# A change to a kernel

A Trainium2 kernel in raw Bass. Each change is traced through the code before it is run; then its result is given, and at the end why.

## The inputs

From the reference program:

~~~python
kernel_name = 'mk_adj_preln_d4_adj_r2_574c8e'
~~~

The reference program's inputs, by name, type and shape:

~~~text
x: float32 [4096, 128]
adj: float32 [4096, 4096]
L0_gnn_W: float32 [128, 128]
L0_gnn_a: float32 [64]
L1_gnn_W_self: float32 [128, 128]
L1_gnn_W_neigh: float32 [128, 128]
L2_gnn_W_msg: float32 [128, 128]
L2_gnn_b_msg: float32 [128]
L2_gnn_W_ih: float32 [384, 128]
L2_gnn_W_hh: float32 [384, 128]
L2_gnn_b_ih: float32 [384]
L2_gnn_b_hh: float32 [384]
L3_gnn_embed: float32 [128, 128]
L3_gnn_layer: float32 [256, 128]
L3_gnn_embed_bias: float32 [128]
L3_gnn_layer_bias: float32 [128]
~~~

## The kernel

This version passes the check below. Parts that the changes do not touch are left out, as marked.

~~~python
import concourse.bass as bass
from concourse import mybir
from contextlib import ExitStack
P = 128
N = 4096
D = 128
NT = N // P
TG = 4
NG = NT // TG
GW = TG * P
HEADS = 4
HD = D // HEADS
SPLIT = 1024.0
EPS_LN = 1e-5
EPS_BALL = 1e-7
MAX_TANH = 1.0 - 1e-6
SERIES_BELOW = 0.25
WIDE_SPREAD = 8.0
PIECE_T = NT // 2
PIECE = PIECE_T * P
NPIECE = 2 * NT
NBUF = 3
DVE_PART = PIECE // 2
ONE_FP8 = float(0x38)
PIECES_STATS, PIECES_PROJ, PIECES_SPLIT, PIECES_MAIN = 1, 1, 1, 5
PIECES_WEIGHTS = 2
FIRST_SPLIT = NG * (PIECES_STATS + PIECES_PROJ) + PIECES_WEIGHTS
FIRST_MAIN = FIRST_SPLIT + NG * PIECES_SPLIT
HI = D + HEADS + 1
LO = D + HEADS
OPW = HI + LO
CHUNKS = N // GW
TURNS_START, TURNS_ROWS, TURNS_MASK, TURNS_LOGITS, TURNS_OUT, TURNS_OPERAND = 3, 11, 3, 3, 4, 7
TURNS_HEAD = 4 + TURNS_LOGITS * CHUNKS + 5 + TURNS_OUT * CHUNKS + 1
TURNS_TILE = TURNS_MASK * CHUNKS + HEADS * TURNS_HEAD
TURN_ROWS = TURNS_START
TURN_ATTEND = TURN_ROWS + TURNS_ROWS * NT
TURN_OPERAND = TURN_ATTEND + TURNS_TILE * NT
TURN_END = TURN_OPERAND + TURNS_OPERAND * NT
MASKED = 1e9
M_SELF, M_NEIGH, M_MSG, M_HR, M_HZ, M_HN, M_EMB, M_TOP, M_BOT = range(9)
NM = 9
M_IH = NM
N_RAW = (NM + 3) * D
R_EMB, R_LAY = 0, D
R_COL = 2 * D
N_ROWS = R_COL + 8
W_TOP = 4096.0
def build_graph_stack(nc, x_rows, adj_pieces, proj, consts0, matrices, vectors, p1_rows, out_rows):
    fp32, fp16, u8, u32 = mybir.dt.float32, mybir.dt.float16, mybir.dt.uint8, mybir.dt.uint32
    fp8 = mybir.dt.float8e4
    ALU = mybir.AluOpType
    ACT = mybir.ActivationFunctionType
    AX = mybir.AxisListType
    import math
    SCALE = 1.0 / math.sqrt(HD)
    with ExitStack() as ctx:
        def sb(name, shape, dt):
            return ctx.enter_context(nc.sbuf_tensor(name, shape, dt))
        def sem(name):
            return ctx.enter_context(nc.semaphore(name))
        adj = sb("adj", [P, NT, NT, P], u8)
        x = sb("x", [P, NT, D], fp32)
        hs_a = sb("hs_a", [P, NT, 2, D], fp16)
        region_op = sb("region_op", [P, NT * OPW], fp16)
        region_st = sb("region_st", [P, NBUF * PIECE], fp32)
        ident = sb("ident", [P, D], fp32)
        ident16 = sb("ident16", [P, D], fp16)
        rowbuf = sb("rowbuf", [P, TG * HI], fp32)
# ... lines 70 to 83 left out
        E0 = 3 * D + 3 * HEADS
        xn_early = early[:, E0:E0 + 2 * GW].rearrange("p (b t d) -> p b t d", b=2, t=TG)
        hT_early = early[:, E0 + 2 * GW:E0 + 4 * GW].rearrange("p (b n) -> p b n", b=2)
        stage = region_st[:].rearrange("p (b n) -> p b n", b=NBUF)
        numden = rowbuf[:].rearrange("p (t c) -> p t c", c=HI)
        xn = rowbuf[:, 0:GW].rearrange("p (t d) -> p t d", d=D)
        at = [0]
        def take_words(n):
            at[0] += n
            return region_st[:, at[0] - n:at[0]]
# ... lines 94 to 98 left out
        def work():
            return take_words(GW)
        aT16, msgT, rT, zT, dT, row16, h3T16, z_rows = [work() for _ in range(8)]
        raw0 = ((NPIECE - 1) % NBUF + 1) * PIECE
        raw = region_st[:, raw0:raw0 + N_RAW].rearrange("p (m d) -> p m d", d=D)
        magnitude = region_st[:, raw0 + N_RAW:raw0 + N_RAW + NM * D].rearrange("p (m d) -> p m d", d=D)
        aT16 = aT16.bitcast(fp16).rearrange("p (a n) -> p a n", a=2)
# ... lines 106 to 115 left out
        def col4(i):
            return scr[:, 4 * i:4 * i + 4]
        def tiles(v):
            return v.rearrange("p (t d) -> p t d", d=D)
        def tile(v, t):
            return v[:, t * D:(t + 1) * D]
# ... lines 122 to 125 left out
        Z_ONLY, H_ONLY, BOTH = (0, 1), (1, 2), (0, 2)
        def pair(i, part):
            return scr[:, 4 * (i + part[0]):4 * (i + part[1])]
# ... lines 129 to 153 left out
        acc = ctx.enter_context(nc.psum_tensor("acc", [P, 8, GW], fp32))
        agg = acc[:, 0:2, :]
        bank = [acc[:, i, :] for i in range(8)]
        tr16 = bank[2].bitcast(fp16).rearrange("p (a n) -> p a n", a=2)
        S = {n: sem(n) for n in (
            "x_in", "proj_in", "c0_in", "c1_in", "c2_in", "landed", "conv_v", "conv_s",
            "consts_set", "dve_step", "act_step", "pool_step",
            "ve_ready", "rs_ready", "st_free", "wa_full", "wa_done", "xn0_ready", "tr0_full", "hT0_ready", "xp_full", "xp_read",
            "ext_ready", "extall_ready", "shift_ready", "w_ready", "whi_ready", "wlo_ready", "y_ready", "hi0_ready", "op0_ready",
# ... lines 163 to 167 left out
            "nrmh_ready", "nrme_ready", "nrmz_ready", "sqe_ready", "sqz_ready", "ln_in", "ln_out", "th_in", "th_out", "tha_in", "tha_out",
            "z_ready", "coef_ready", "zs_ready", "bhi_ready", "norms_full", "ssa_ready", "ssc_ready", "p2_full", "v_ready",
            "x4_ready", "out_done")}
        landing = [sem(f"landing{b}") for b in range(NBUF)]
        block = ctx.enter_context(nc.Block())
        def tile_of(g, t):
            return bass.ds(g * TG + t, 1)
        def group_of(g):
            return bass.ds(g * TG, TG)
        class Steps:
            def __init__(self, eng, s):
                self.eng, self.s, self.base, self.g, self.per, self.k = eng, s, 0, 0, 0, 0
            def loop(self, g, per):
                self.g, self.per, self.k = g, per, 0
            def end(self, trips):
                assert self.k == self.per, (self.k, self.per)
                self.base += trips * self.per
                self.g, self.per, self.k = 0, 0, 0
            def step(self, ins):
                ins.then_inc(self.s, 1)
                self.k += 1
                if not self.per:
                    self.base, self.k = self.base + 1, 0
            def settle(self):
                self.eng.wait_ge(self.s, self.base + self.g * self.per + self.k)
            def link(self, ins):
                self.step(ins)
                self.settle()
        @block.sync
        def _(sp):
            sp.dma_start(x[:], x_rows).then_inc(S["x_in"], 16)
            sp.dma_start(pw, proj).then_inc(S["proj_in"], 16)
            sp.dma_start(ident[:], consts0).then_inc(S["c0_in"], 16)
            for n in range(NBUF):
                sp.dma_start(stage[:, n, :], adj_pieces[n]).then_inc(landing[n], 16)
            sp.wait_ge(landing[0], 16)
            sp.sem_inc(S["landed"], 1)
            def relay_and_refill(r, n_of, b):
                nxt = (b + 1) % NBUF
                sp.wait_ge(landing[nxt], 16 * r + (32 if nxt == 0 else 16))
                sp.sem_inc(S["landed"], 1)
                sp.wait_ge(S["conv_v"], n_of + 1)
                sp.wait_ge(S["conv_s"], n_of + 1)
                sp.dma_start(stage[:, b, :], adj_pieces[bass.ds(n_of + NBUF, 1)].rearrange("a p n -> p (a n)")
                             if not isinstance(n_of, int) else adj_pieces[n_of + NBUF]).then_inc(landing[b], 16)
            rounds = (NPIECE - NBUF) // NBUF
            with sp.Fori(0, rounds) as r:
                for b in range(NBUF):
                    relay_and_refill(r, r * NBUF + b, b)
            for n in range(rounds * NBUF, NPIECE - NBUF):
                relay_and_refill(n // NBUF, n, n % NBUF)
            for n in range(NPIECE - NBUF + 1, NPIECE):
                sp.wait_ge(landing[n % NBUF], 16 * (n // NBUF + 1))
                sp.sem_inc(S["landed"], 1)
            sp.wait_ge(S["conv_v"], NPIECE - 1)
            sp.wait_ge(S["conv_s"], NPIECE - 1)
            sp.dma_start(raw.rearrange("p m d -> p (m d)"), matrices).then_inc(S["c1_in"], 16)
            sp.wait_ge(S["conv_v"], NPIECE)
            sp.wait_ge(S["conv_s"], NPIECE)
            sp.dma_start(vec, vectors).then_inc(S["c2_in"], 16)
            sp.wait_ge(S["flag_ready"], 1)
            general = sp.value_load(flag, min_val=0, max_val=1)
            with sp.If(general > 0):
                sp.wait_ge(S["c1_in"], 16)
                sp.wait_ge(S["c2_in"], 16)
                sp.dma_start(x[:], x_rows).then_inc(S["gen_in"], 16)
                sp.dma_start(gw, proj).then_inc(S["gen_in"], 16)
# ... lines 235 to 247 left out
            def fetch_p1(g):
                buf = p1_in[:, bass.ds(g % 2 * GW, GW)] if not isinstance(g, int) else p1_in[:, g % 2 * GW:(g % 2 + 1) * GW]
                sp.dma_start(tiles(buf), p1_rows[:, group_of(g), :]).then_inc(S["p1_in"], 16)
            def store(g):
                sp.wait_ge(S["x4_ready"], g + 1)
                sp.dma_start(out_rows[:, group_of(g), :], x[:, group_of(g), :]).then_inc(S["out_done"], 16)
# ... lines 254 to 264 left out
        def _(dve):
            v = nc.vector
            me = Steps(dve, S["dve_step"])
            def copy(dst, src):
                return v.tensor_scalar(dst, src, 1.0, None, ALU.mult)
            def convert(n):
                dve.wait_ge(S["landed"], n + 1)
                adj_flat = adj[:].rearrange("p i j n -> p (i j n)")
                src = region_st[:, bass.ds((n % NBUF) * PIECE, DVE_PART)]
                v.tensor_scalar(adj_flat[:, bass.ds(n * PIECE, DVE_PART)], src, ONE_FP8, None, ALU.mult).then_inc(S["conv_v"], 1)
            def anchor():
                v.memset(small[:, 50:51], 0.0)
            def statistics(g):
                anchor()
                for t in range(TG):
                    me.step(v.bn_stats(st[:, t, :], x[:, tile_of(g, t), :].rearrange("p a d -> p (a d)")))
                me.settle()
                anchor()
                for t in range(TG):
                    me.step(v.bn_aggr(mv[:, t, :], st[:, t, :]))
                me.settle()
                me.step(copy(mean[:, group_of(g)].rearrange("p (t a) -> p t a", a=1), mv[:, :, 0:1]))
                v.tensor_scalar(rs[:, group_of(g)].rearrange("p (t a) -> p t a", a=1), mv[:, :, 1:2], EPS_LN,
                                1.0 / SPLIT ** 2, ALU.add, ALU.mult).then_inc(S["ve_ready"], 1)
            def normalised(g, dst, steps=True):
                for t in range(TG):
                    last = v.tensor_scalar(dst(t), x[:, tile_of(g, t), :].rearrange("p a d -> p (a d)"),
                                           mean[:, tile_of(g, t)],
                                           rs[:, tile_of(g, t)], ALU.subtract, ALU.mult)
                    if steps and t < TG - 1:
                        me.step(last)
                return last
# ... lines 297 to 301 left out
            v.memset(small[:, 49:50], 0.0).then_inc(S["consts_set"], 1)
            dve.wait_ge(S["proj_in"], 16)
            me.step(copy(pwa[:, 0:D], pw[:, 0:D]))
            me.step(v.tensor_tensor_reduce(out=junk, in0=pw[:, D:2 * D], in1=pw[:, D:2 * D], scale=1.0, scalar=0.0,
                                           op0=ALU.mult, op1=ALU.add, accum_out=ext[:, 8:9]))
            dve.wait_ge(S["wa_full"], 1)
            copy(pwa[:, D:D + HEADS], bank[4][:, 0:HEADS]).then_inc(S["wa_done"], 1)
            dve.wait_ge(S["x_in"], 16)
            with dve.Fori(0, NG) as g:
                me.loop(g, 2 * TG + 1)
                statistics(g)
                convert(g)
            me.end(NG)
            dve.wait_ge(S["rs_ready"], NG)
            def early_rows(g):
                normalised(g, lambda t: xn_early[:, bass.ds(g % 2, 1), t, :].rearrange("p a d -> p (a d)")
                           if not isinstance(g, int) else xn_early[:, g % 2, t, :], steps=False).then_inc(S["xn0_ready"], 1)
            early_rows(0)
            with dve.Fori(1, NG) as g:
                convert(g + NG * PIECES_STATS - 1)
                dve.wait_ge(S["tr0_full"], g)
                early_rows(g)
            convert(NG * (PIECES_STATS + PIECES_PROJ) - 1)
            dve.wait_ge(S["xp_read"], NG)
            me.step(v.tensor_reduce(ext[:, 0:4], w[:].rearrange("p t h -> p h t"), AX.X, ALU.max))
            me.link(v.tensor_reduce(ext[:, 4:8], w[:].rearrange("p t h -> p h t"), AX.X, ALU.min))
            v.tensor_scalar(ext[:, 4:8], ext[:, 4:8], -1.0, None, ALU.mult).then_inc(S["ext_ready"], 1)
            convert(FIRST_SPLIT - 2)
            dve.wait_ge(S["extall_ready"], 1)
            me.link(v.tensor_tensor(rden[:, 0:4], extall[:, 0:4], extall[:, 4:8], ALU.add))
            me.link(v.tensor_reduce(wide, rden[:, 0:4], AX.X, ALU.max))
            me.link(v.tensor_scalar(wide, wide, WIDE_SPREAD / SCALE, None, ALU.is_gt))
            me.link(v.tensor_scalar(rden[:, 4:5], extall[:, 8:9], (60000.0 / SPLIT) ** 2 / D, None, ALU.is_gt))
            me.step(v.tensor_tensor(wide, wide, rden[:, 4:5], ALU.max))
            v.tensor_scalar(shift, extall[:, 0:4], -SCALE, math.log(SPLIT), ALU.mult, ALU.add).then_inc(S["shift_ready"], 1)
            convert(FIRST_SPLIT - 1)
            dve.wait_ge(S["w_ready"], HEADS)
            me.step(v.memset(op0[:, :, D + HEADS:HI], 1.0))
            dve.wait_ge(S["whi_ready"], 1)
            v.tensor_tensor(op0[:, :, HI + D:OPW], w[:], op0[:, :, D:D + HEADS], ALU.subtract).then_inc(S["wlo_ready"], 1)
            with dve.Fori(0, NG) as g:
                y = xp[:, group_of(g), :]
                yh = y.rearrange("p t (h d) -> p (t h) d", d=HD)
                wb = w[:, group_of(g), :].rearrange("p t h -> p (t h)")
                wb = wb.rearrange("p (c a) -> p c a", a=1).to_broadcast([P, TG * HEADS, HD])
                v.tensor_tensor(yh, yh, wb, ALU.mult).then_inc(S["y_ready"], 1)
                convert(g + FIRST_SPLIT)
                dve.wait_ge(S["y_ready"], g + 1)
                dve.wait_ge(S["hi0_ready"], g + 1)
                v.tensor_tensor(op0[:, group_of(g), HI:HI + D], y, op0[:, group_of(g), 0:D],
                                ALU.subtract).then_inc(S["op0_ready"], 1)
            def attend(g, n, prev):
                last = isinstance(g, int) and g == NG - 1
                for i in range(NPIECE - n if last else 3):
                    convert(n + i)
                    if i == 1 and prev is not None:
                        low_operand(prev, 0, xn, hs_a)
                if last:
                    dve.wait_ge(S["c1_in"], 16)
                    me.link(v.tensor_scalar(magnitude.bitcast(u32), raw[:, 0:NM, :].bitcast(u32), 0x7FFFFFFF, None, ALU.bitwise_and))
                    v.tensor_reduce(top, magnitude, AX.X, ALU.max).then_inc(S["top_ready"], 1)
                dve.wait_ge(S["acc_full"], (g + 1) * TG)
                sums = acc[:, bass.ds(g % 2 * TG, TG), :] if not isinstance(g, int) else acc[:, g % 2 * TG:(g % 2 + 1) * TG, :]
                me.step(v.tensor_scalar(deg[:, group_of(g)].rearrange("p (t a) -> p t a", a=1), sums[:, :, D + HEADS:HI],
                                        1.0, None, ALU.mult))
                me.link(v.tensor_scalar(rden.rearrange("p (t h) -> p t h", h=HEADS), sums[:, :, D:D + HEADS],
                                        1e-12, None, ALU.max))
                me.link(v.reciprocal(rden, rden))
                num = sums[:, :, 0:D].rearrange("p t (h d) -> p t h d", d=HD)
                rb = rden.rearrange("p (t h a) -> p t h a", h=HEADS, a=1).to_broadcast([P, TG, HEADS, HD])
                v.tensor_tensor(xn.rearrange("p t (h d) -> p t h d", d=HD), num, rb, ALU.mult).then_inc(S["acc_read"], 1)
                if not last:
                    convert(n + 3)
                dve.wait_ge(S["acc_read"], g + 1)
                me.link(v.tensor_tensor(x[:, group_of(g), :], x[:, group_of(g), :], xn, ALU.add))
                statistics(g)
                if not last:
                    convert(n + 4)
                high_operand(g, 0, xn)
                if last:
                    low_operand(g, 0, xn, hs_a)
            def high_operand(g, count, xnew):
                dve.wait_ge(S["rs_ready"], g + NG + count + 1)
                normalised(g, lambda t: xnew[:, t, :]).then_inc(S["xnew_ready"], 1)
            def low_operand(g, count, xnew, hs):
                dve.wait_ge(S["hi_ready"], g + count + 1)
                dve.wait_ge(S["xnew_ready"], g + count + 1)
                v.scalar_tensor_tensor(hs[:, group_of(g), 1, :], xnew, 0.0, hs[:, group_of(g), 0, :],
                                       ALU.max, ALU.subtract).then_inc(S["hs_ready"], 1)
                dve.wait_ge(S["hs_ready"], g + count + 1)
            attend(0, FIRST_MAIN, None)
            with dve.Fori(1, NG - 1) as g:
                me.loop(g - 1, 4 + 2 * TG + 1 + TG - 1)
                attend(g, g * PIECES_MAIN + FIRST_MAIN, g - 1)
            me.end(NG - 2)
            attend(NG - 1, (NG - 1) * PIECES_MAIN + FIRST_MAIN, NG - 2)
            def general_attention():
                turn = S["turn"]
                def row_of(v3, i):
                    return v3[:, bass.ds(i, 1), :].rearrange("p a d -> p (a d)")
                def tile_statistics(i, at, scale):
                    dve.wait_ge(turn, at)
                    anchor()
                    v.bn_stats(gst, row_of(x, i)).then_inc(turn, 1)
                    dve.wait_ge(turn, at + 1)
                    anchor()
                    v.bn_aggr(gmv, gst).then_inc(turn, 1)
                    dve.wait_ge(turn, at + 2)
                    v.tensor_scalar(grs, gmv[:, 1:2], EPS_LN, scale, ALU.add, ALU.mult).then_inc(turn, 1)
                    dve.wait_ge(turn, at + 4)
                    v.tensor_scalar(gxn, row_of(x, i), gmv[:, 0:1], grs, ALU.subtract, ALU.mult).then_inc(turn, 1)
# ... lines 413 to 513 left out
            def low_aggregate(g, count):
                dve.wait_ge(S["aThi_ready"], g + count + 1)
                src = agg[:, bass.ds((g + count) % 2, 1), :].rearrange("p a n -> p (a n)")
                v.scalar_tensor_tensor(aT16[:, 1, :], src, 1.0 / SPLIT, aT16[:, 0, :], ALU.mult,
                                       ALU.subtract).then_inc(S["aT_ready"], 1)
# ... lines 519 to 533 left out
            C = col4
            def artanh_start(part):
                nrm, (clipped, floored) = pair(NE_Z, part), (pair(CL, part), pair(NRM, part))
                me.step(v.tensor_scalar(floored, nrm, EPS_BALL, None, ALU.max))
                v.tensor_scalar(clipped, nrm, EPS_BALL, MAX_TANH, ALU.max, ALU.min).then_inc(S["ln_in"], 1)
            def artanh_series(part, count):
                clipped, square, series = pair(CL, part), pair(PP, part), pair(SER, part)
                dve.wait_ge(S["ln_in"], count)
                me.link(v.tensor_tensor(square, clipped, clipped, ALU.mult))
                me.step(v.reciprocal(pair(KAP, part), pair(NRM, part)))
                me.link(v.tensor_scalar(series, square, 1.0 / 11, None, ALU.mult))
                for k in (9, 7, 5, 3):
                    me.link(v.scalar_tensor_tensor(series, series, 1.0 / k, square, ALU.add, ALU.mult))
                me.step(v.scalar_tensor_tensor(series, series, 1.0, clipped, ALU.add, ALU.mult))
                me.step(v.tensor_scalar(pair(MASK, part), clipped, SERIES_BELOW, None, ALU.is_lt))
            def artanh_finish(part, count):
                series, at = pair(SER, part), pair(AT, part)
                dve.wait_ge(S["ln_out"], count)
                me.link(v.tensor_tensor(at, pair(LNP, part), pair(LNM, part), ALU.subtract))
                me.link(v.scalar_tensor_tensor(series, at, -0.5, series, ALU.mult, ALU.add))
                me.link(v.tensor_tensor(series, series, pair(MASK, part), ALU.mult))
                me.link(v.scalar_tensor_tensor(at, at, 0.5, series, ALU.mult, ALU.add))
                me.link(v.tensor_tensor(pair(KAP, part), at, pair(KAP, part), ALU.mult))
            def dots(e_tiles, bias, scale):
                for t in range(TG):
                    me.step(v.tensor_tensor_reduce(out=tile(dve_junk, t), in0=e_tiles(t), in1=bias, scale=scale,
                                                   scalar=0.0, op0=ALU.mult, op1=ALU.add, accum_out=C(DOT)[:, t:t + 1]))
            def exp_argument(kappa):
                me.link(v.tensor_tensor(C(N2), C(NE_E), kappa, ALU.mult))
                v.tensor_scalar(C(N2), C(N2), EPS_BALL, None, ALU.max).then_inc(S["th_in"], 1)
# ... lines 564 to 580 left out
            def ball_rows(e_tiles, bias):
                for t in range(TG):
                    me.step(v.tensor_scalar(tile(z_rows, t), e_tiles(t), C(CA)[:, t:t + 1], None, ALU.mult))
                me.settle()
                for t in range(TG):
                    last = v.scalar_tensor_tensor(tile(z_rows, t), bias, C(CB)[:, t:t + 1], tile(z_rows, t), ALU.mult, ALU.add)
                    if t < TG - 1:
                        me.step(last)
                last.then_inc(S["z_ready"], 1)
            def layer2(a, b, c):
                A, B, E = a is not None, b is not None, c is not None
# ... lines 592 to 656 left out
            def layer3(a, b):
                A, B = a is not None, b is not None
                def vrow(t):
                    return tile(dT, t)
# ... lines 661 to 712 left out
        def _(pool):
            q = nc.gpsimd
            def power(dst, src, half):
                return q.tensor_tensor(dst, src, half, ALU.pow)
            pool.wait_ge(S["consts_set"], 1)
            def inverse_deviation(g, count):
                pool.wait_ge(S["ve_ready"], g + count + 1)
                power(rs[:, group_of(g)], rs[:, group_of(g)], mhalf).then_inc(S["rs_ready"], 1)
            with pool.Fori(0, NG) as g:
                inverse_deviation(g, 0)
            pool.wait_ge(S["ext_ready"], 1)
            q.partition_all_reduce(extall, ext, P, bass.bass_isa.ReduceOp.max).then_inc(S["extall_ready"], 1)
            with pool.Fori(0, NG - 1) as g:
                inverse_deviation(g, NG)
            pool.wait_ge(S["top_ready"], 1)
            q.partition_all_reduce(topall, top, P, bass.bass_isa.ReduceOp.max).then_inc(S["topall_ready"], 1)
            inverse_deviation(NG - 1, NG)
            pool.wait_ge(S["flag_ready"], 1)
            general = pool.value_load(flag, min_val=0, max_val=1)
            with pool.If(general > 0):
                for first, per in ((TURN_ROWS, TURNS_ROWS), (TURN_OPERAND, TURNS_OPERAND)):
                    with pool.Fori(0, NT) as i:
                        pool.wait_ge(S["turn"], i * per + (first + 3))
                        power(grs, grs, mhalf[:, 0:1]).then_inc(S["turn"], 1)
                pool.wait_ge(S["turn"], TURN_END + 1)
            with pool.Fori(0, NG) as g:
                inverse_deviation(g, 2 * NG)
            def norm_h(g):
                pool.wait_ge(S["ssh_ready"], g + 1)
                power(col4(NE_H), col4(SSH), phalf).then_inc(S["nrmh_ready"], 1)
            def norm_e(g, count):
                pool.wait_ge(S["sqe_ready"], g + count + 1)
                power(col4(NE_E), col4(SSE), phalf).then_inc(S["nrme_ready"], 1)
            def norm_z(g):
                pool.wait_ge(S["sqz_ready"], g + 1)
                power(col4(NE_Z), col4(SSZ), phalf).then_inc(S["nrmz_ready"], 1)
            inverse_deviation(0, 3 * NG)
            with pool.Fori(1, NG) as g:
                norm_h(g - 1)
                norm_e(g - 1, 0)
                inverse_deviation(g, 3 * NG)
                norm_z(g - 1)
            norm_h(NG - 1)
            norm_e(NG - 1, 0)
            norm_z(NG - 1)
            def norms_3(g):
                pool.wait_ge(S["ssa_ready"], g + 1)
                power(col4(NE_H), col4(SSA), phalf).then_inc(S["nrmh_ready"], 1)
                pool.wait_ge(S["ssc_ready"], g + 1)
                power(col4(NE_Z), col4(SSC), phalf).then_inc(S["nrmz_ready"], 1)
            norms_3(0)
            with pool.Fori(1, NG) as g:
                norm_e(g - 1, NG)
                norms_3(g)
            norm_e(NG - 1, NG)
        @block.scalar
        def _(act):
            a = nc.scalar
            def convert(n):
                act.wait_ge(S["landed"], n + 1)
                adj_flat = adj[:].rearrange("p i j n -> p (i j n)")
                a.activation(adj_flat[:, bass.ds(n * PIECE + DVE_PART, PIECE - DVE_PART)],
                             region_st[:, bass.ds((n % NBUF) * PIECE + DVE_PART, PIECE - DVE_PART)], ACT.Copy,
                             scale=ONE_FP8).then_inc(S["conv_s"], 1)
            def relu_rows_T(g):
                act.wait_ge(S["tr0_full"], g + 1)
                dst = hT_early[:, bass.ds(g % 2, 1), :].rearrange("p a n -> p (a n)") if not isinstance(g, int) else hT_early[:, g % 2, :]
                a.activation(dst, bank[4], ACT.Relu, scale=1.0 / SPLIT).then_inc(S["hT0_ready"], 1)
            def projections(g):
                act.wait_ge(S["xp_full"], g + 1)
                for half in range(2):
                    b = bank[5 + half][:, 0:2 * (D + HEADS)].rearrange("p (t c) -> p t c", c=D + HEADS)
                    a.activation(xp[:, bass.ds(g * TG + 2 * half, 2), :], b[:, :, 0:D], ACT.Copy)
                    last = a.activation(w[:, bass.ds(g * TG + 2 * half, 2), :], b[:, :, D:D + HEADS], ACT.Copy)
                last.then_inc(S["xp_read"], 1)
            with act.Fori(0, NG) as g:
                convert(g)
            relu_rows_T(0)
            with act.Fori(1, NG) as g:
                convert(g + NG * PIECES_STATS - 1)
                relu_rows_T(g)
                projections(g - 1)
            projections(NG - 1)
            convert(NG * (PIECES_STATS + PIECES_PROJ) - 1)
            convert(FIRST_SPLIT - 2)
            act.wait_ge(S["shift_ready"], 1)
            for h in range(HEADS):
                wh = w[:, :, h:h + 1].rearrange("p t a -> p (t a)")
                a.activation(wh, wh, ACT.Exp, bias=shift[:, h:h + 1], scale=SCALE).then_inc(S["w_ready"], 1)
            act.wait_ge(S["w_ready"], HEADS)
            a.copy(op0[:, :, D:D + HEADS], w[:]).then_inc(S["whi_ready"], 1)
            convert(FIRST_SPLIT - 1)
            with act.Fori(0, NG) as g:
                act.wait_ge(S["y_ready"], g + 1)
                a.copy(op0[:, group_of(g), 0:D], xp[:, group_of(g), :]).then_inc(S["hi0_ready"], 1)
                convert(g + FIRST_SPLIT)
            def high_part(g, cnt, src, hs, func):
                act.wait_ge(S["xnew_ready"], g + cnt + 1)
                a.activation(hs[:, group_of(g), 0, :], src, func).then_inc(S["hi_ready"], 1)
            convert(FIRST_MAIN)
            with act.Fori(0, NG - 1) as g:
                for i in range(1, PIECES_MAIN):
                    convert(g * PIECES_MAIN + (FIRST_MAIN + i))
                convert(g * PIECES_MAIN + (FIRST_MAIN + PIECES_MAIN))
                high_part(g, 0, xn, hs_a, ACT.Relu)
            for n in range(FIRST_MAIN + (NG - 1) * PIECES_MAIN + 1, NPIECE):
                convert(n)
            high_part(NG - 1, 0, xn, hs_a, ACT.Relu)
            def own_rows_T(g, cnt):
                act.wait_ge(S["pre_tr"], g + cnt + 1)
                a.activation(hT16, tr16, ACT.Copy).then_inc(S["pre_hT"], 1)
            def high_aggregate(g, cnt, square):
                act.wait_ge(S["agg_full"], g + cnt + 1)
                src = agg[:, bass.ds((g + cnt) % 2, 1), :].rearrange("p a n -> p (a n)")
                if square:
                    a.activation(msgT, src, ACT.Square, scale=1.0 / SPLIT)
                a.activation(aT16[:, 0, :], src, ACT.Copy, scale=1.0 / SPLIT).then_inc(S["aThi_ready"], 1)
            def square_sums(src, sums, scale=1.0):
                for t in range(TG):
                    last = a.activation(tile(junk8, t), src(t), ACT.Square, scale=scale, accum_out=sums[:, t:t + 1])
                return last
            def logarithms(part, n):
                act.wait_ge(S["ln_in"], n)
                a.activation(pair(LNP, part), pair(CL, part), ACT.Ln, bias=1.0)
                a.activation(pair(LNM, part), pair(CL, part), ACT.Ln, bias=1.0, scale=-1.0).then_inc(S["ln_out"], 1)
            def tanh_of(n):
                act.wait_ge(S["th_in"], n)
                a.activation(col4(TH), col4(N2), ACT.Tanh).then_inc(S["th_out"], 1)
# ... lines 841 to 853 left out
            def layer2(s, b, c):
                A, B, E = s is not None, b is not None, c is not None
# ... lines 856 to 909 left out
            def layer3(c, b):
                A, B = c is not None, b is not None
# ... lines 912 to 928 left out
        def _(pe):
            mm = nc.tensor.matmul
            adj8 = adj[:].bitcast(fp8)
            def transposes(src, dst):
                for t in range(TG):
                    last = nc.tensor.transpose(dst[:, t * D:(t + 1) * D], src(t), ident[:])
                return last
            def per_tile(srcT, weights, dst):
                for t in range(TG):
                    last = mm(dst[:, t * D:(t + 1) * D], srcT[:, t * D:(t + 1) * D], weights, start=True, stop=True)
                return last
# ... lines 940 to 954 left out
            pe.wait_ge(S["wlo_ready"], 1)
            def attend(it, jts):
                for jt in jts:
                    mm(bank[it % (2 * TG)][:, 0:HI], adj8[:, it, jt, :], op0[:, jt, 0:HI], start=(jt == 0), stop=False)
                    last = mm(bank[it % (2 * TG)][:, 0:LO], adj8[:, it, jt, :], op0[:, jt, HI:OPW], start=False,
                              stop=(jt == NT - 1))
                return last
            def tile_is_in(it):
                pe.wait_ge(S["conv_v"], 2 * (it + 1))
                pe.wait_ge(S["conv_s"], 2 * (it + 1))
            for g in range(NG):
                pe.wait_ge(S["op0_ready"], g + 1)
                for it in range(2 * TG):
# ... lines 968 to 972 left out
            for it in range(2 * TG, NT):
                tile_is_in(it)
                if it % TG == 0:
                    pe.wait_ge(S["acc_read"], it // TG - 1)
                attend(it, range(NT)).then_inc(S["acc_full"], 1)
            def split_transposes(src):
                for part in range(2):
                    for t in range(TG):
                        last = nc.tensor.transpose(tr16[:, part, t * D:(t + 1) * D], src(part, t), ident16[:])
                return last
            def rows_times(srcT, m, dst):
                for t in range(TG):
                    for part, other in ((0, 0), (0, 1), (1, 0)):
                        last = mm(tile(dst, t), srcT[:, part, t * D:(t + 1) * D], w16[:, other, m, :],
                                  start=(part + other == 0), stop=(part == 1))
                return last
            def matrix_times(m, srcT, dst, stop=True):
                for other, part in ((0, 0), (0, 1), (1, 0)):
                    last = mm(dst, w16[:, other, m, :], srcT[:, part, :], start=(part + other == 0), stop=(stop and other == 1))
                return last
            def own_transposes(s):
                c = s % NG
                if s == 0:
                    pe.wait_ge(S["w16_ready"], 1)
                hs = hs_a if s < NG else hs_b
                split_transposes(lambda part, t: hs[:, c * TG + t, part, :]).then_inc(S["pre_tr"], 1)
            def own_self(s):
                pe.wait_ge(S["pre_hT"], s + 1)
                if s:
                    pe.wait_ge(S["xnew_ready"], s + NG)
                else:
                    pe.wait_ge(S["w16_ready"], 1)
                rows_times(hT16, M_SELF, bank[4]).then_inc(S["l1_self"], 1)
            def neighbours(s):
                pe.wait_ge(S["aT_ready"], s + 1)
                rows_times(aT16, M_NEIGH, bank[3]).then_inc(S["l1_neigh"], 1)
            def hidden_gates(s):
                pe.wait_ge(S["pre_hT"], s + 1)
                if s > NG:
                    pe.wait_ge(S["rz_ready"], s - NG)
                    pe.wait_ge(S["x3_ready"], s - NG)
                    if s > NG + 1:
                        pe.wait_ge(S["p1_ready"], s - NG - 1)
                else:
                    pe.wait_ge(S["hs_ready"], 2 * NG)
                matrix_times(M_HR, hT16, bank[4], stop=False)
                matrix_times(M_HZ, hT16, bank[5], stop=False)
                matrix_times(M_HN, hT16, bank[7])
            def message(s):
                pe.wait_ge(S["aT_ready"], s + 1)
                if s > NG:
                    pe.wait_ge(S["t_ready"], s - NG)
                matrix_times(M_MSG, aT16, bank[6]).then_inc(S["msg_full"], 1)
            def message_gates(s):
                pe.wait_ge(S["msg_ready"], s - NG + 1)
                mm(bank[4], tile(w_ih, 0), msgT, start=False, stop=True)
                mm(bank[5], tile(w_ih, 1), msgT, start=False, stop=True)
                mm(bank[6], tile(w_ih, 2), msgT, start=True, stop=True).then_inc(S["gates_full"], 1)
            def update_back(s):
                pe.wait_ge(S["u_ready"], s - NG + 1)
                for t in range(TG):
                    last = nc.tensor.transpose(tile(bank[7], t), tile(zT, t), ident[:])
                last.then_inc(S["uT_full"], 1)
            def new_transposes(s):
                pe.wait_ge(S["row16_ready"], s - NG + 1)
                split_transposes(lambda part, t: row16[:, part, t, :]).then_inc(S["h3_tr"], 1)
            def embed(s):
                pe.wait_ge(S["h3T_ready"], s - NG + 1)
                if s > NG:
                    pe.wait_ge(S["z_ready"], s - NG)
                rows_times(h3T16, M_EMB, bank[3]).then_inc(S["emb_full"], 1)
            def own_part(s):
                if s > NG:
                    pe.wait_ge(S["p1_ready"], s - NG)
                if s + 1 < 2 * NG:
                    pe.wait_ge(S["rz_ready"], s - NG + 2)
                rows_times(h3T16, M_TOP, bank[4]).then_inc(S["top_full"], 1)
            def norms(s):
                pe.wait_ge(S["aT_ready"], s + 1)
                for t in range(TG):
                    last = mm(bank[5][:, t:t + 1], tile(msgT, t), ones_col, start=True, stop=True)
                last.then_inc(S["norms_full"], 1)
            def bottom(s):
                pe.wait_ge(S["aT_ready"], s + 1)
                if s == 2 * NG:
                    pe.wait_ge(S["z_ready"], NG)
                rows_times(aT16, M_BOT, bank[3]).then_inc(S["p2_full"], 1)
# ... lines 1060 to 1065 left out
            FIRST, SECOND, THIRD = 2 * NG, 2 * NG + 1, 2 * NG + 2
# ... lines 1067 to 1069 left out
            def aggregate(s, first, end):
                layer, c = s // NG + 1, s % NG
                hs = hs_b if layer == 2 else hs_a
                if s >= 2 and first == 0:
                    pe.wait_ge(S["aT_ready"], s - 1)
                dst = agg[:, s % 2, :].rearrange("p (a b) -> p a b", a=TG)
                for k in range(first, end):
                    jt, part = k // 2, k % 2
                    if s == THIRD and k in after_first:
                        after_first[k](FIRST)
                    if s == THIRD and k in after_second:
                        after_second[k](SECOND)
                    if s == 1 and k in both_zero:
                        both_zero[k](0)
                    if k and s not in (0, 1, SECOND, THIRD) and k in after[(s - 1) // NG + 1]:
                        after[(s - 1) // NG + 1][k](s - 1)
                    if k in late and NG <= s - 2 < 2 * NG - 1:
                        late[k](s - 2)
                    if k in back and NG <= s - 1 < 2 * NG - 1:
                        back[k](s - 1)
                    if s and k in own[layer]:
                        own[layer][k](s)
                    if (c == 0 or s == SECOND) and jt % TG == 0 and part == 0:
                        pe.wait_ge(S["hs_ready"], (layer - 1) * NG + jt // TG + 1)
                    last = mm(dst, hs[:, jt, part, :], adj8[:, c * TG:(c + 1) * TG, jt, :],
                              start=(k == 0), stop=(k == 2 * NT - 1))
                if end == 2 * NT:
                    last.then_inc(S["agg_full"], 1)
            aggregate(0, 0, 36)
            pe.wait_ge(S["acc_read"], NG)
            pe.wait_ge(S["odd_ready"], 1)
            mm(bank[4][0:1, 0:1], odd, ones_col, start=True, stop=True).then_inc(S["odd_sum"], 1)
# ... lines 1102 to 1158 left out
def kernel(**inputs):
# ... lines 1160 to 1184 left out
    args = [nc.dram_tensor(k, a.shape, _mybir.dt.from_np(a.dtype), kind="ExternalInput").ap() for k, a in arrays.items()]
    p1 = nc.dram_tensor("p1_rows", (P, NT, D), _mybir.dt.float32, kind="Internal").ap()
    out = nc.dram_tensor("out_rows", (P, NT, D), _mybir.dt.float32, kind="ExternalOutput").ap()
# ... lines 1188 to 1191 left out
~~~

## The check

Each version is built for the chip and then run in the instruction-level simulator with its race detector on. The run must end, and the outputs must be finite and agree with the reference within bounds. A version can fail by a data race, a semaphore race, a deadlock, NaN or inf, wrong values, a read of memory that it has not written, or a refusal by the build. The simulator fills memory that was never written with NaN and refuses most reads of bytes that still belong to an earlier tile. The race detector takes semaphore waits and drains, with what follows from them, as order. Queue order serves between TensorE's matmuls and transposes, except in the row-tile case below; on another engine it does not order a compute instruction's write after an earlier compute instruction's read, whatever the distance. It also counts as data races, when nothing orders them, two engines on one PSUM bank and 32-partition quadrant, reads included; two matmuls from different row tiles of one tiling mode into one bank and quadrant; and two Pool instructions in which different Q7 cores both read or both write the same 16 partitions, the cores being counted from each operand's start partition. A wait on an engine's compute instruction covers its earlier compute instructions. Most reads of SBUF or PSUM bytes last written under another tensor's name are refused, padding included.

## Change 1, to the kernel above

~~~diff
--- before.py
+++ after.py
@@ -19,13 +19,9 @@
 PIECE_T = NT // 2
 PIECE = PIECE_T * P
 NPIECE = 2 * NT
-NBUF = 3
-DVE_PART = PIECE // 2
 ONE_FP8 = float(0x38)
-PIECES_STATS, PIECES_PROJ, PIECES_SPLIT, PIECES_MAIN = 1, 1, 1, 5
-PIECES_WEIGHTS = 2
-FIRST_SPLIT = NG * (PIECES_STATS + PIECES_PROJ) + PIECES_WEIGHTS
-FIRST_MAIN = FIRST_SPLIT + NG * PIECES_SPLIT
+WORK = 3 * PIECE
+AHEAD = 8
 HI = D + HEADS + 1
 LO = D + HEADS
 OPW = HI + LO
@@ -63,7 +59,7 @@
         x = sb("x", [P, NT, D], fp32)
         hs_a = sb("hs_a", [P, NT, 2, D], fp16)
         region_op = sb("region_op", [P, NT * OPW], fp16)
-        region_st = sb("region_st", [P, NBUF * PIECE], fp32)
+        region_st = sb("region_st", [P, WORK], fp32)
         ident = sb("ident", [P, D], fp32)
         ident16 = sb("ident16", [P, D], fp16)
         rowbuf = sb("rowbuf", [P, TG * HI], fp32)
@@ -84,7 +80,6 @@
         E0 = 3 * D + 3 * HEADS
         xn_early = early[:, E0:E0 + 2 * GW].rearrange("p (b t d) -> p b t d", b=2, t=TG)
         hT_early = early[:, E0 + 2 * GW:E0 + 4 * GW].rearrange("p (b n) -> p b n", b=2)
-        stage = region_st[:].rearrange("p (b n) -> p b n", b=NBUF)
         numden = rowbuf[:].rearrange("p (t c) -> p t c", c=HI)
         xn = rowbuf[:, 0:GW].rearrange("p (t d) -> p t d", d=D)
         at = [0]
@@ -99,7 +94,7 @@
         def work():
             return take_words(GW)
         aT16, msgT, rT, zT, dT, row16, h3T16, z_rows = [work() for _ in range(8)]
-        raw0 = ((NPIECE - 1) % NBUF + 1) * PIECE
+        raw0 = PIECE
         raw = region_st[:, raw0:raw0 + N_RAW].rearrange("p (m d) -> p m d", d=D)
         magnitude = region_st[:, raw0 + N_RAW:raw0 + N_RAW + NM * D].rearrange("p (m d) -> p m d", d=D)
         aT16 = aT16.bitcast(fp16).rearrange("p (a n) -> p a n", a=2)
@@ -156,7 +151,7 @@
         bank = [acc[:, i, :] for i in range(8)]
         tr16 = bank[2].bitcast(fp16).rearrange("p (a n) -> p a n", a=2)
         S = {n: sem(n) for n in (
-            "x_in", "proj_in", "c0_in", "c1_in", "c2_in", "landed", "conv_v", "conv_s",
+            "x_in", "proj_in", "c0_in", "c1_in", "c2_in",
             "consts_set", "dve_step", "act_step", "pool_step",
             "ve_ready", "rs_ready", "st_free", "wa_full", "wa_done", "xn0_ready", "tr0_full", "hT0_ready", "xp_full", "xp_read",
             "ext_ready", "extall_ready", "shift_ready", "w_ready", "whi_ready", "wlo_ready", "y_ready", "hi0_ready", "op0_ready",
@@ -168,7 +163,7 @@
             "nrmh_ready", "nrme_ready", "nrmz_ready", "sqe_ready", "sqz_ready", "ln_in", "ln_out", "th_in", "th_out", "tha_in", "tha_out",
             "z_ready", "coef_ready", "zs_ready", "bhi_ready", "norms_full", "ssa_ready", "ssc_ready", "p2_full", "v_ready",
             "x4_ready", "out_done")}
-        landing = [sem(f"landing{b}") for b in range(NBUF)]
+        adj_in = [sem(f"adj_in{it}") for it in range(NT)]
         block = ctx.enter_context(nc.Block())
         def tile_of(g, t):
             return bass.ds(g * TG + t, 1)
@@ -198,32 +193,7 @@
             sp.dma_start(x[:], x_rows).then_inc(S["x_in"], 16)
             sp.dma_start(pw, proj).then_inc(S["proj_in"], 16)
             sp.dma_start(ident[:], consts0).then_inc(S["c0_in"], 16)
-            for n in range(NBUF):
-                sp.dma_start(stage[:, n, :], adj_pieces[n]).then_inc(landing[n], 16)
-            sp.wait_ge(landing[0], 16)
-            sp.sem_inc(S["landed"], 1)
-            def relay_and_refill(r, n_of, b):
-                nxt = (b + 1) % NBUF
-                sp.wait_ge(landing[nxt], 16 * r + (32 if nxt == 0 else 16))
-                sp.sem_inc(S["landed"], 1)
-                sp.wait_ge(S["conv_v"], n_of + 1)
-                sp.wait_ge(S["conv_s"], n_of + 1)
-                sp.dma_start(stage[:, b, :], adj_pieces[bass.ds(n_of + NBUF, 1)].rearrange("a p n -> p (a n)")
-                             if not isinstance(n_of, int) else adj_pieces[n_of + NBUF]).then_inc(landing[b], 16)
-            rounds = (NPIECE - NBUF) // NBUF
-            with sp.Fori(0, rounds) as r:
-                for b in range(NBUF):
-                    relay_and_refill(r, r * NBUF + b, b)
-            for n in range(rounds * NBUF, NPIECE - NBUF):
-                relay_and_refill(n // NBUF, n, n % NBUF)
-            for n in range(NPIECE - NBUF + 1, NPIECE):
-                sp.wait_ge(landing[n % NBUF], 16 * (n // NBUF + 1))
-                sp.sem_inc(S["landed"], 1)
-            sp.wait_ge(S["conv_v"], NPIECE - 1)
-            sp.wait_ge(S["conv_s"], NPIECE - 1)
             sp.dma_start(raw.rearrange("p m d -> p (m d)"), matrices).then_inc(S["c1_in"], 16)
-            sp.wait_ge(S["conv_v"], NPIECE)
-            sp.wait_ge(S["conv_s"], NPIECE)
             sp.dma_start(vec, vectors).then_inc(S["c2_in"], 16)
             sp.wait_ge(S["flag_ready"], 1)
             general = sp.value_load(flag, min_val=0, max_val=1)
@@ -267,11 +237,6 @@
             me = Steps(dve, S["dve_step"])
             def copy(dst, src):
                 return v.tensor_scalar(dst, src, 1.0, None, ALU.mult)
-            def convert(n):
-                dve.wait_ge(S["landed"], n + 1)
-                adj_flat = adj[:].rearrange("p i j n -> p (i j n)")
-                src = region_st[:, bass.ds((n % NBUF) * PIECE, DVE_PART)]
-                v.tensor_scalar(adj_flat[:, bass.ds(n * PIECE, DVE_PART)], src, ONE_FP8, None, ALU.mult).then_inc(S["conv_v"], 1)
             def anchor():
                 v.memset(small[:, 50:51], 0.0)
             def statistics(g):
@@ -310,7 +275,6 @@
             with dve.Fori(0, NG) as g:
                 me.loop(g, 2 * TG + 1)
                 statistics(g)
-                convert(g)
             me.end(NG)
             dve.wait_ge(S["rs_ready"], NG)
             def early_rows(g):
@@ -318,15 +282,12 @@
                            if not isinstance(g, int) else xn_early[:, g % 2, t, :], steps=False).then_inc(S["xn0_ready"], 1)
             early_rows(0)
             with dve.Fori(1, NG) as g:
-                convert(g + NG * PIECES_STATS - 1)
                 dve.wait_ge(S["tr0_full"], g)
                 early_rows(g)
-            convert(NG * (PIECES_STATS + PIECES_PROJ) - 1)
             dve.wait_ge(S["xp_read"], NG)
             me.step(v.tensor_reduce(ext[:, 0:4], w[:].rearrange("p t h -> p h t"), AX.X, ALU.max))
             me.link(v.tensor_reduce(ext[:, 4:8], w[:].rearrange("p t h -> p h t"), AX.X, ALU.min))
             v.tensor_scalar(ext[:, 4:8], ext[:, 4:8], -1.0, None, ALU.mult).then_inc(S["ext_ready"], 1)
-            convert(FIRST_SPLIT - 2)
             dve.wait_ge(S["extall_ready"], 1)
             me.link(v.tensor_tensor(rden[:, 0:4], extall[:, 0:4], extall[:, 4:8], ALU.add))
             me.link(v.tensor_reduce(wide, rden[:, 0:4], AX.X, ALU.max))
@@ -334,7 +295,6 @@
             me.link(v.tensor_scalar(rden[:, 4:5], extall[:, 8:9], (60000.0 / SPLIT) ** 2 / D, None, ALU.is_gt))
             me.step(v.tensor_tensor(wide, wide, rden[:, 4:5], ALU.max))
             v.tensor_scalar(shift, extall[:, 0:4], -SCALE, math.log(SPLIT), ALU.mult, ALU.add).then_inc(S["shift_ready"], 1)
-            convert(FIRST_SPLIT - 1)
             dve.wait_ge(S["w_ready"], HEADS)
             me.step(v.memset(op0[:, :, D + HEADS:HI], 1.0))
             dve.wait_ge(S["whi_ready"], 1)
@@ -345,17 +305,14 @@
                 wb = w[:, group_of(g), :].rearrange("p t h -> p (t h)")
                 wb = wb.rearrange("p (c a) -> p c a", a=1).to_broadcast([P, TG * HEADS, HD])
                 v.tensor_tensor(yh, yh, wb, ALU.mult).then_inc(S["y_ready"], 1)
-                convert(g + FIRST_SPLIT)
                 dve.wait_ge(S["y_ready"], g + 1)
                 dve.wait_ge(S["hi0_ready"], g + 1)
                 v.tensor_tensor(op0[:, group_of(g), HI:HI + D], y, op0[:, group_of(g), 0:D],
                                 ALU.subtract).then_inc(S["op0_ready"], 1)
-            def attend(g, n, prev):
+            def attend(g, prev):
                 last = isinstance(g, int) and g == NG - 1
-                for i in range(NPIECE - n if last else 3):
-                    convert(n + i)
-                    if i == 1 and prev is not None:
-                        low_operand(prev, 0, xn, hs_a)
+                if prev is not None:
+                    low_operand(prev, 0, xn, hs_a)
                 if last:
                     dve.wait_ge(S["c1_in"], 16)
                     me.link(v.tensor_scalar(magnitude.bitcast(u32), raw[:, 0:NM, :].bitcast(u32), 0x7FFFFFFF, None, ALU.bitwise_and))
@@ -370,13 +327,9 @@
                 num = sums[:, :, 0:D].rearrange("p t (h d) -> p t h d", d=HD)
                 rb = rden.rearrange("p (t h a) -> p t h a", h=HEADS, a=1).to_broadcast([P, TG, HEADS, HD])
                 v.tensor_tensor(xn.rearrange("p t (h d) -> p t h d", d=HD), num, rb, ALU.mult).then_inc(S["acc_read"], 1)
-                if not last:
-                    convert(n + 3)
                 dve.wait_ge(S["acc_read"], g + 1)
                 me.link(v.tensor_tensor(x[:, group_of(g), :], x[:, group_of(g), :], xn, ALU.add))
                 statistics(g)
-                if not last:
-                    convert(n + 4)
                 high_operand(g, 0, xn)
                 if last:
                     low_operand(g, 0, xn, hs_a)
@@ -389,12 +342,12 @@
                 v.scalar_tensor_tensor(hs[:, group_of(g), 1, :], xnew, 0.0, hs[:, group_of(g), 0, :],
                                        ALU.max, ALU.subtract).then_inc(S["hs_ready"], 1)
                 dve.wait_ge(S["hs_ready"], g + count + 1)
-            attend(0, FIRST_MAIN, None)
+            attend(0, None)
             with dve.Fori(1, NG - 1) as g:
                 me.loop(g - 1, 4 + 2 * TG + 1 + TG - 1)
-                attend(g, g * PIECES_MAIN + FIRST_MAIN, g - 1)
+                attend(g, g - 1)
             me.end(NG - 2)
-            attend(NG - 1, (NG - 1) * PIECES_MAIN + FIRST_MAIN, NG - 2)
+            attend(NG - 1, NG - 2)
             def general_attention():
                 turn = S["turn"]
                 def row_of(v3, i):
@@ -714,6 +667,12 @@
             q = nc.gpsimd
             def power(dst, src, half):
                 return q.tensor_tensor(dst, src, half, ALU.pow)
+            def fetch(it):
+                src = adj_pieces[2 * it:2 * it + 2].rearrange("a p n -> p a n")
+                dst = adj[:].bitcast(fp8)[:, it, :, :].rearrange("p (a j) n -> p a (j n)", a=2)
+                pool.dma_start(dst, src).then_inc(adj_in[it], 16)
+            for it in range(AHEAD):
+                fetch(it)
             pool.wait_ge(S["consts_set"], 1)
             def inverse_deviation(g, count):
                 pool.wait_ge(S["ve_ready"], g + count + 1)
@@ -722,7 +681,9 @@
                 inverse_deviation(g, 0)
             pool.wait_ge(S["ext_ready"], 1)
             q.partition_all_reduce(extall, ext, P, bass.bass_isa.ReduceOp.max).then_inc(S["extall_ready"], 1)
-            with pool.Fori(0, NG - 1) as g:
+            for g in range(NG - 1):
+                for it in range(AHEAD + g * TG, min(AHEAD + (g + 1) * TG, NT)):
+                    fetch(it)
                 inverse_deviation(g, NG)
             pool.wait_ge(S["top_ready"], 1)
             q.partition_all_reduce(topall, top, P, bass.bass_isa.ReduceOp.max).then_inc(S["topall_ready"], 1)
@@ -768,12 +729,6 @@
         @block.scalar
         def _(act):
             a = nc.scalar
-            def convert(n):
-                act.wait_ge(S["landed"], n + 1)
-                adj_flat = adj[:].rearrange("p i j n -> p (i j n)")
-                a.activation(adj_flat[:, bass.ds(n * PIECE + DVE_PART, PIECE - DVE_PART)],
-                             region_st[:, bass.ds((n % NBUF) * PIECE + DVE_PART, PIECE - DVE_PART)], ACT.Copy,
-                             scale=ONE_FP8).then_inc(S["conv_s"], 1)
             def relu_rows_T(g):
                 act.wait_ge(S["tr0_full"], g + 1)
                 dst = hT_early[:, bass.ds(g % 2, 1), :].rearrange("p a n -> p (a n)") if not isinstance(g, int) else hT_early[:, g % 2, :]
@@ -785,39 +740,25 @@
                     a.activation(xp[:, bass.ds(g * TG + 2 * half, 2), :], b[:, :, 0:D], ACT.Copy)
                     last = a.activation(w[:, bass.ds(g * TG + 2 * half, 2), :], b[:, :, D:D + HEADS], ACT.Copy)
                 last.then_inc(S["xp_read"], 1)
-            with act.Fori(0, NG) as g:
-                convert(g)
             relu_rows_T(0)
             with act.Fori(1, NG) as g:
-                convert(g + NG * PIECES_STATS - 1)
                 relu_rows_T(g)
                 projections(g - 1)
             projections(NG - 1)
-            convert(NG * (PIECES_STATS + PIECES_PROJ) - 1)
-            convert(FIRST_SPLIT - 2)
             act.wait_ge(S["shift_ready"], 1)
             for h in range(HEADS):
                 wh = w[:, :, h:h + 1].rearrange("p t a -> p (t a)")
                 a.activation(wh, wh, ACT.Exp, bias=shift[:, h:h + 1], scale=SCALE).then_inc(S["w_ready"], 1)
             act.wait_ge(S["w_ready"], HEADS)
             a.copy(op0[:, :, D:D + HEADS], w[:]).then_inc(S["whi_ready"], 1)
-            convert(FIRST_SPLIT - 1)
             with act.Fori(0, NG) as g:
                 act.wait_ge(S["y_ready"], g + 1)
                 a.copy(op0[:, group_of(g), 0:D], xp[:, group_of(g), :]).then_inc(S["hi0_ready"], 1)
-                convert(g + FIRST_SPLIT)
             def high_part(g, cnt, src, hs, func):
                 act.wait_ge(S["xnew_ready"], g + cnt + 1)
                 a.activation(hs[:, group_of(g), 0, :], src, func).then_inc(S["hi_ready"], 1)
-            convert(FIRST_MAIN)
-            with act.Fori(0, NG - 1) as g:
-                for i in range(1, PIECES_MAIN):
-                    convert(g * PIECES_MAIN + (FIRST_MAIN + i))
-                convert(g * PIECES_MAIN + (FIRST_MAIN + PIECES_MAIN))
+            with act.Fori(0, NG) as g:
                 high_part(g, 0, xn, hs_a, ACT.Relu)
-            for n in range(FIRST_MAIN + (NG - 1) * PIECES_MAIN + 1, NPIECE):
-                convert(n)
-            high_part(NG - 1, 0, xn, hs_a, ACT.Relu)
             def own_rows_T(g, cnt):
                 act.wait_ge(S["pre_tr"], g + cnt + 1)
                 a.activation(hT16, tr16, ACT.Copy).then_inc(S["pre_hT"], 1)
@@ -960,8 +901,7 @@
                               stop=(jt == NT - 1))
                 return last
             def tile_is_in(it):
-                pe.wait_ge(S["conv_v"], 2 * (it + 1))
-                pe.wait_ge(S["conv_s"], 2 * (it + 1))
+                pe.wait_ge(adj_in[it], 16)
             for g in range(NG):
                 pe.wait_ge(S["op0_ready"], g + 1)
                 for it in range(2 * TG):
~~~

### Trace

1. The diff, in order.
   - Constants: `NBUF`, `DVE_PART` and the `PIECES_*`/`FIRST_*` names go; `WORK = 3 * PIECE` and `AHEAD = 8` arrive.
   - `region_st` is sized by `WORK`; `stage` goes; `raw0 = PIECE`.
   - Semaphores `landed`, `conv_v`, `conv_s` and three `landing` go; `adj_in[0..31]` arrive.
   - SP: the staging relay goes, and with it the `conv_*` waits before the loads of `raw` and `vec`.
   - DVE: every `convert` goes, with its `landed` wait; `attend` loses `n`.
   - Pool: `fetch(it)` writes `adj` by DMA, 8 tiles first, then 4 per trip of a Python loop.
   - ACT: every `convert` goes; `high_part` becomes one loop over 8 groups.
   - PE: `tile_is_in` waits on `adj_in[it]` in place of `conv_v` and `conv_s`.

2. Sizes. NT = 32, PIECE = 2048, NPIECE = 64, so the old `raw0` was (63 % 3 + 1) * 2048 = 2048, equal to `PIECE`. `region_st` had 3 * 2048 words and still has 6144. `raw` ends at 2048 + 1536 = 3584 and `magnitude` at 4736. No layout moved. About 26 more semaphores on roughly 100 names stays under the 256 on the core, of which some are reserved.

3. Is the new DMA legal? `pool.dma_start(dst, src)` goes from DRAM pieces (staged as fp32 before) to fp8. The Trainium skill's DMA page reserves casting for SWDGE, which GpSimd issues. The source is [128, 2, 2048], and the destination `adj8[:, it]` split by a=2 is the same shape, 4096 bytes per partition with the partition in dim 0. The value 1.0 becomes byte 0x38, which is what `ONE_FP8` wrote. Each tile has its own semaphore raised by 16, so no two DMAs share a count.

4. Are all tiles fetched, without a cycle? The prologue covers 0..7. Trip g = 0 fetches 8..11, g = 3 fetches 20..23, g = 5 fetches 28..31, g = 6 fetches none. Trip g then waits `ve_ready` 9 + g, which DVE raises in `attend(g)` after `acc_full` 4(g+1). For g = 0 that needs tiles 0..7, for g = 2 tiles 8..11, fetched at trip 0. The loop never waits on a tile it has yet to fetch. The first phase needs `ext_ready` and no tile at all.

5. Early DVE and ACT without converts. In `statistics(g+1)` the write of `mv` follows `me.settle()` on the new `bn_stats`, which covers the earlier `rs` read of `mv`. `early_rows(g)` waits `tr0_full` g before reusing its half. At `relu_rows_T(g)`, ACT has already waited `xp_full` g - 1 inside `projections(g - 2)`, so PE is done with that half of `hT_early`. These orders never came from a convert.

6. `attend` on DVE and `high_part` on ACT. `low_operand(prev)` waits `hi_ready`, writes `hs_a`, then waits `hs_ready`; only afterwards is `xn` overwritten by `num * rb`. ACT's read of `xn` is covered by `hi_ready`. Steps per trip are 4 + 9 + 3, as `me.loop` states, since converts were never counted. `hi_ready` g needs `xnew_ready` g, raised at the end of `attend(g - 1)`, so no cycle closes here.

7. SP loads. `raw` and `vec` now land at the start. The staging was the visible earlier occupant of `region_st`, and DVE reads `raw` only after `c1_in` 16. The exact place of `vec` is left out, so no finding rests on it.

8. Which orders went with the PE's old waits? `tile_is_in(it)` waited `conv_v` 2(it+1) and `conv_s` 2(it+1), and a wait on an engine's compute instruction covers its earlier compute instructions. For it = 31 that was `conv_v` 64, the convert of piece 63, issued by DVE in `attend(7)` and so after all of `attend(6)`, including its PSUM reads. The new wait, `adj_in[31]`, is for a DMA and does not cover `attend(6)`. Does some PE write of PSUM need that lost order?

9. During the main loop, tile `it` writes `bank[it % 8]`, and at `it % TG == 0` PE waits `acc_read` it//4 - 1. At it = 8 that is 1 (group 0, banks 0..3 read), at it = 12 it is 2, at it = 24 it is 5 (group 4, banks 0..3), at it = 28 it is 6 (group 5, banks 4..7). Each reuse inside the loop is covered.

10. Group 6 is tiles 24..27 in banks 0..3. DVE reads them in `attend(6)` through `sums` and then raises `acc_read` to 7. After tile 31 PE runs `aggregate(0, 0, 36)`, whose `dst = agg[:, s % 2, :]` with s = 0 is `acc` bank 0. Its first matmul, k = 0, has `start=(k == 0)` and overwrites all of bank 0, where tile 24's sums lie. What precedes it?
    - `s >= 2` is false, so there is no `aT_ready` wait.
    - `c == 0`, jt = 0, part = 0 gives `pe.wait_ge(S["hs_ready"], 1)`.
    - The highest `acc_read` waited so far is 6.
    `hs_ready` 1 comes from `low_operand(0)` in `attend(1)`, well before `attend(6)`. The wait `pe.wait_ge(S["acc_read"], NG)` comes only after these 36 matmuls.

11. Can a later wait in the 36 matmuls help? Values of k from 0 to 35 reach jt = 17, so `hs_ready` goes to 5 at jt = 16, raised by `low_operand(4)` in `attend(5)`. This too precedes the reads of group 6, and it comes after the first write anyway. The hooks `own`, `late`, `back` and `both_zero` need s ≥ 1. The dictionaries in lines 1060 to 1065 and 1067 to 1069 are left out, but nothing printed there issues a wait, and the diff adds none.

12. So DVE's reads of `sums[:, :, D + HEADS:HI]`, `D:D + HEADS` and `0:D` from bank 0 in `attend(6)` stand unordered with PE's write of bank 0. Before the change, `conv_v` 64 ordered them. The PSUM page states that two engines on one bank and quadrant must be guarded by a semaphore, and that TensorE and VectorE there collide without arbitration.

13. The remaining places. After `acc_read` 8 the other banks are released. The general path is partly left out; any `adj` reads on DVE would come after `acc_full`, which follows PE's waits on all `adj_in`.

14. Weighing: the DMA, its coverage and its waits hold. The missing order between group 6's PSUM reads and the first `aggregate` matmul exists on every schedule as a missing edge, whatever the timing, so the race detector should report it on bank 0. Overwritten sums giving wrong values would be a consequence that depends on timing. A refusal of the casting DMA by the build is the lesser alternative. The forecast is a data race.

Verdict before the run: it fails with a data race (chance of passing: 6 in 100).

### Result

The version failed with a data race.

~~~text
PsumBankConflict: PSUM bank conflict (core 0): PE WRITE(acc) and the earlier DVE READ(acc) both use PSUM bank 0, partitions 0-31, and nothing orders them: the earlier instruction is DVE instruction #300 and engine PE is only synchronized with DVE instructions through #278.
Prior Instruction I-487 : DVE TensorTensor out=[dt.float32@rowbuf_set:[[532, 128], [1, 512]]] in=[dt.float32@acc_set:R[DVE_tmp_490][[4096, 128], [512, 4], [1, 128]], dt.float32@small_set+32:[[252, 128], [1, 16], [0, 32]]] op=AluOpType.mult  update:S[acc_read]++1
Current Instruction I-5399 :  PE Matmult wait:S[hs_ready]>=1 out=[dt.float32@acc_set:[[4096, 128], [1, 512]]] in=[dt.float8e4@adj_set:[[131072, 128], [4096, 4], [1, 128]], dt.float16@hs_a_set:[[8192, 128], [1, 128]]] start_tensor_calc=True stop_tensor_calc=False tile_size=(128, 128) tile_position=(0, 0) 
~~~

## Trying a fix

Steps 10 and 12 found this. Current I-5399 is the k = 0 matmul waiting hs_ready 1; prior I-487 is group 6's bank 0 read, DVE #300. #278 is group 5's acc_read instruction, one 22-instruction trip earlier. The write needs acc_read 7.

~~~diff
--- before.py
+++ after.py
@@ -1036,4 +1036,5 @@
                 if end == 2 * NT:
                     last.then_inc(S["agg_full"], 1)
+            pe.wait_ge(S["acc_read"], NG - 1)
             aggregate(0, 0, 36)
             pe.wait_ge(S["acc_read"], NG)
~~~

Count 7 is raised by group 6's last PSUM read, the other two being settled before it, so bank 0 is free. That count needs only tile 27, issued before the wait, so no cycle arises. Groups 6 and 7 leave banks 1 to 7 to the existing wait for NG. The remaining risk is another order formerly lent by the converts, especially in left-out layer code, or wrong values after this point, which the first run never reached. Chance of passing: 84 in 100.

The patched version passed the check.

The run confirms that `acc_read` 7 before `aggregate(0, 0, 36)` closes the race, and that the check meets no second fault; the patched version was not run on a chip. The patch cures the fault without adding more order than needed. It gives up only an overlap of PE's first `aggregate` matmuls with group 6's reads, which the passing kernel did not allow either. The whole of change 1 stays.

## Why change 1 failed

The check's bank-and-quadrant rule decides the case; the Trainium skill's PSUM page also asks for a semaphore guard by bank and quadrant. Before the change, `pe.wait_ge(S["conv_v"], 2 * (it + 1))` asked for 64 at it = 31, and a wait on an engine's compute instruction covers its earlier compute instructions, so group 6's reads were covered.

On a chip nothing orders the pair either: if they overlap, the page gives `PSUM_COLLISION` and wrong reads, and a late read would see overwritten sums (not run).

The trace in hindsight. The forecast was right, for the real cause. Steps 8, 10 and 12 decided it, and they hold: step 8 asked which order left with `conv_v` 64, step 10 found bank 0 guarded by `hs_ready` 1 with `acc_read` known to 6, and step 12 named the pair of engines and the bank. Step 7 left the place of `vec` open and step 13 the general path, both on left-out lines; step 11 relied on hooks whose tables are left out but which need a later s. The pass of the patched version settles, for the check, the casting DMA of step 3 and the early loads of step 7.

To carry over. When a wait on an engine's progress is replaced by a wait on a DMA, list the earlier instructions of that engine that the old wait covered, and check every later access that conflicts with one of them for another order, in PSUM by bank and quadrant; here it was the first PSUM write after the loop against the last reads of that bank.
